# A change to a kernel

A Trainium2 kernel in Tile for eight cores. Each change is traced through the code before it is run; then its result is given, and at the end why.

## The inputs

From the reference program:

~~~python
kernel_name = 'mk_adj_resnorm_d2_adj_r2_3d3980'
~~~

The reference program's inputs, by name, type and shape, before any split over the cores:

~~~text
x: bfloat16 [64, 128, 128]
adj: bfloat16 [128, 128]
L0_gnn_W: bfloat16 [128, 384]
L1_gnn_Wg0: bfloat16 [128, 128]
L1_gnn_bg0: bfloat16 [128]
L1_gnn_Wg1: bfloat16 [128, 128]
L1_gnn_bg1: bfloat16 [128]
L1_gnn_Wih: bfloat16 [4, 512, 128]
L1_gnn_Whh: bfloat16 [4, 512, 128]
L1_gnn_bih: bfloat16 [4, 512]
L1_gnn_bhh: bfloat16 [4, 512]
~~~

## The kernel

This version passes the check below.

~~~python
import math
import concourse.bass as bass
from concourse import mybir
from concourse.masks import make_identity
BF = mybir.dt.bfloat16
F32 = mybir.dt.float32
ALU = mybir.AluOpType
ACTF = mybir.ActivationFunctionType
AX = mybir.AxisListType
GATE = [0, 1, 3, 2]
def input_shard_spec():
    return {"x": (("core_a", "core_b", "hbm"), None, None)}
def kernel(tc, ins, outs):
    nc = tc.nc
    P = 128
    NG, NB = 2, 4
    x, adj, W = ins["x"], ins["adj"], ins["L0_gnn_W"]
    Wg0, bg0 = ins["L1_gnn_Wg0"], ins["L1_gnn_bg0"]
    Wg1, bg1 = ins["L1_gnn_Wg1"], ins["L1_gnn_bg1"]
    Wih, Whh = ins["L1_gnn_Wih"], ins["L1_gnn_Whh"]
    bih, bhh = ins["L1_gnn_bih"], ins["L1_gnn_bhh"]
    out = outs[0]
    sc = 1.0 / math.sqrt(32.0)
    with (
        tc.sbuf_pool(name="const", bufs=1) as cp,
        tc.sbuf_pool(name="work", bufs=2) as wp,
        tc.psum_pool(name="ps", bufs=1) as pp,
        tc.tile_pool(name="dr", bufs=1, space=bass.MemoryType.DRAM) as dp,
    ):
        def bank(name):
            return pp.tile([P, 512], F32, name=name, tag="bank", bufs=8)
        def flat(ap):
            return ap.rearrange("p a b -> p (a b)")
        def over_b(ap):
            return ap.unsqueeze(1).to_broadcast([P, NB, P])
        xt = [cp.tile([P, NB, P], BF, name=f"x{g}") for g in range(NG)]
        adj_sb = cp.tile([P, P], BF, name="adj_sb")
        W_sb = cp.tile([P, 384], BF, name="W_sb")
        wg0 = cp.tile([P, P], BF, name="wg0")
        wg1 = cp.tile([P, P], BF, name="wg1")
        b0r = cp.tile([P, P], BF, name="b0r")
        b1r = cp.tile([P, P], BF, name="b1r")
        bias8 = cp.tile([P, 4, P], BF, name="bias8")
        wih_raw = cp.tile([P, 4, 4, P], BF, name="wih_raw")
        whh_raw = cp.tile([P, 3, 4, P], BF, name="whh_raw")
        def load_x(g):
            nc.sync.dma_start(out=xt[g][:], in_=x[NB * g:NB * g + NB].rearrange("b t f -> t b f"))
        load_x(0)
        nc.scalar.dma_start(out=W_sb[:], in_=W[:, :])
        nc.sync.dma_start(out=adj_sb[:], in_=adj[:, :])
        load_x(1)
        idf = cp.tile([P, P], F32, name="idf")
        make_identity(nc, idf[:])
        ident = cp.tile([P, P], BF, name="ident")
        nc.vector.tensor_copy(ident[:], idf[:])
        one = cp.tile([P, 1], F32, name="one")
        nc.vector.memset(one[:], 1.0)
        junk = cp.tile([P, 1], F32, name="junk")
        nc.scalar.activation(junk[:], one[:], ACTF.Ln)
        epsc = cp.tile([P, 1], F32, name="epsc")
        nc.vector.memset(epsc[:], 1e-5)
        onec = cp.tile([P, 1], BF, name="onec")
        nc.vector.memset(onec[:], 1.0)
        rs = cp.tile([P, P], BF, name="rs")
        rsb = cp.tile([P, NB, P], BF, name="rsb")
        E = cp.tile([P, 4, 256], BF, name="E")
        msel = cp.tile([P, 16, P], BF, name="msel")
        mTp = [cp.tile([P, P], BF, name=f"mTp{g}") for g in range(NG)]
        for t in (mTp[0], mTp[1]):
            nc.vector.memset(t[:], 0.0)
        vaug = []
        for g in range(NG):
            v = cp.tile([P, NB, 4, 33], BF, name=f"vaug{g}")
            nc.gpsimd.memset(v[:, :, :, 32:33], 1.0)
            vaug.append(v)
        nc.gpsimd.tensor_scalar(msel[:], idf[:, 0:16].unsqueeze(2).to_broadcast([P, 16, P]), -1.0, 0.0, ALU.mult, ALU.add)
        for t in (b0r, b1r, rs):
            nc.gpsimd.memset(t[:], 0.0)
        nc.gpsimd.memset(flat(bias8[:]), 0.0)
        nc.gpsimd.memset(flat(rsb[:]), 0.0)
        nc.scalar.dma_start(out=wg0[:], in_=Wg0[:, :])
        nc.scalar.dma_start(out=wg1[:], in_=Wg1[:, :])
        nc.sync.dma_start(out=wih_raw[:, 0:2], in_=Wih[0:2].rearrange("p (c r) k -> r p c k", r=P))
        nc.sync.dma_start(out=whh_raw[:], in_=Whh[1:4].rearrange("p (c r) k -> r p c k", r=P))
        nc.sync.dma_start(out=wih_raw[:, 2:4], in_=Wih[2:4].rearrange("p (c r) k -> r p c k", r=P))
        nc.sync.dma_start(out=b0r[0:1], in_=bg0[:].unsqueeze(0))
        nc.sync.dma_start(out=b1r[0:1], in_=bg1[:].unsqueeze(0))
        nc.sync.dma_start(out=bias8[0:4], in_=bih[:, :].rearrange("p (g h) -> g p h", g=4))
        nc.sync.dma_start(out=bias8[4:8], in_=bhh[:, :].rearrange("p (g h) -> g p h", g=4))
        mb = cp.tile([P, P], BF, name="mb")
        adjT = cp.tile([P, P], BF, name="adjT")
        mbT = cp.tile([P, P], BF, name="mbT")
        x1 = [cp.tile([P, NB, P], BF, name=f"x1_{g}") for g in range(NG)]
        x1w = [cp.tile([P, 4, P], BF, name=f"x1w{g}") for g in range(NG)]
        hT = [cp.tile([P, NB, P], BF, name=f"hT{g}") for g in range(NG)]
        def masks():
            nc.vector.tensor_scalar(mb[:], adj_sb[:], 0.0, -1e30, ALU.is_equal, ALU.mult)
            tp = bank("adjp")[:].bitcast(BF)
            nc.tensor.transpose(tp[:, 0:P], adj_sb[:], ident[:])
            nc.vector.tensor_copy(adjT[:], tp[:, 0:P])
            nc.vector.tensor_scalar(mbT[:], adjT[:], 0.0, -1e30, ALU.is_equal, ALU.mult)
        def project(g):
            tp = bank("tp")[:].bitcast(BF)
            for b in range(NB):
                nc.tensor.transpose(tp[:, P * b:P * b + P], xt[g][:, b], ident[:])
            xT = wp.tile([P, 512], BF, name="xT")
            nc.scalar.copy(xT[:], tp[:, 0:512])
            qkT = wp.tile([P, 2, NB, P], BF, name="qkT")
            for k in range(2):
                ps = bank("qk")
                nc.tensor.matmul(ps[:], W_sb[:, P * k:P * k + P], xT[:], start=True, stop=True)
                eng = nc.vector.tensor_copy if k == 0 else nc.scalar.copy
                eng(flat(qkT[:, k]), ps[:])
            vp = bank("vp")
            for b in range(NB):
                nc.tensor.matmul(vp[:, P * b:P * b + P], xT[:, P * b:P * b + P], W_sb[:, 256:384], start=(b == 0), stop=(b == NB - 1), skip_group_check=True)
            nc.scalar.copy(vaug[g][:, :, :, 0:32], vp[:].rearrange("p (b h d) -> p b h d", b=NB, h=4))
            return qkT
        def scores(qkT, k):
            Ss = [bank(f"S{h}") for h in range(4)]
            mask = mb if k == 0 else mbT
            for h in range(4):
                nc.tensor.matmul(Ss[h][:], ident[:], over_b(mask[:]), start=True, stop=False, skip_group_check=True)
            for b in range(NB):
                for h in range(4):
                    r = slice(32 * h, 32 * h + 32)
                    nc.tensor.matmul(Ss[h][:, P * b:P * b + P], qkT[r, k, b], qkT[r, 1 - k, b], start=False, stop=(k == 0 and b == NB - 1), skip_group_check=True)
            return Ss
        def row_max(g, Ss):
            m = wp.tile([P, 4, NB], BF, name="m")
            for h in range(4):
                nc.vector.reduce_max(m[:, h], Ss[h][:].rearrange("p (b t) -> p b t", b=NB), AX.X)
            mt = bank("mt")[:].bitcast(BF)
            nc.tensor.transpose(mt[0:16, 0:P], flat(m[:]), ident[:])
            nc.scalar.copy(mTp[g][0:16], mt[0:16, 0:P])
        def softmax_v(g, Ts):
            PT = wp.tile([P, 4, NB, P], BF, name="PT")
            for h in range(4):
                for b in range(NB):
                    nc.tensor.matmul(Ts[h][:, P * b:P * b + P], msel[:, 4 * h + b], mTp[g][:], start=False, stop=(b == NB - 1), skip_group_check=True)
                nc.scalar.activation(flat(PT[:, h]), Ts[h][:], ACTF.Exp, scale=sc)
            att = wp.tile([P, NB, 4, 32], BF, name="att")
            for a in range(2):
                pv = bank("pv")
                for b in range(2):
                    for h in range(4):
                        o = b * 132 + h * 33
                        nc.tensor.matmul(pv[:, o:o + 33], PT[:, h, 2 * a + b], vaug[g][:, 2 * a + b, h], start=(b == 0 and h == 0), stop=(b == 1 and h == 3), skip_group_check=True)
                pvv = pv[:, 0:264].rearrange("p (c d) -> p c d", d=33)
                rec = wp.tile([P, 8], F32, name="rec")
                nc.vector.reciprocal(rec[:], pvv[:, :, 32])
                nc.vector.tensor_tensor(att[:, 2 * a:2 * a + 2].rearrange("p b h d -> p (b h) d"), pvv[:, :, 0:32], rec[:].unsqueeze(2).to_broadcast([P, 8, 32]), ALU.mult)
            y = wp.tile([P, NB, P], BF, name="y")
            nc.vector.tensor_tensor(flat(y[:]), att[:].rearrange("p b h d -> p (b h d)"), flat(xt[g][:]), ALU.add)
            st = wp.tile([P, NB, 6], F32, name="st")
            mv = wp.tile([P, NB, 2], F32, name="mv")
            for b in range(NB):
                nc.vector.bn_stats(st[:, b], y[:, b])
            for b in range(NB):
                nc.vector.bn_aggr(mv[:, b], st[:, b])
            rstd = wp.tile([P, NB], F32, name="rstd")
            nc.scalar.activation(rstd[:], mv[:, :, 1], ACTF.Ln, bias=epsc[:])
            nc.scalar.activation(rstd[:], rstd[:], ACTF.Exp, scale=-0.5)
            for b in range(NB):
                nc.vector.tensor_scalar(x1[g][:, b], y[:, b], mv[:, b, 0:1], rstd[:, b:b + 1], ALU.subtract, ALU.mult)
        def bounce(g):
            xd = dp.tile([NB, P, P], BF, name=f"xd{g}")
            nc.sync.dma_start(out=xd[:].rearrange("b t f -> t b f"), in_=x1[g][:])
            nc.sync.dma_start(out=x1w[g][:], in_=xd[:].rearrange("b (k j) f -> (b k) j f", j=4))
        def gcn(g):
            z = bank("z")
            for b in range(NB):
                nc.tensor.matmul(z[:, P * b:P * b + P], x1[g][:, b], adjT[:], start=(b == 0), stop=(b == NB - 1), skip_group_check=True)
            zT = wp.tile([P, NB, P], BF, name="zT")
            nc.scalar.copy(flat(zT[:]), z[:])
            u = bank("u")
            nc.tensor.matmul(u[:], rs[:], over_b(b0r[:]), start=True, stop=False, skip_group_check=True)
            for b in range(NB):
                nc.tensor.matmul(u[:, P * b:P * b + P], zT[:, b], wg0[:], start=False, stop=(b == NB - 1), skip_group_check=True)
            h1 = wp.tile([P, NB, P], BF, name="h1")
            nc.vector.tensor_relu(flat(h1[:]), u[:])
            z2 = bank("z2")
            for b in range(NB):
                nc.tensor.matmul(z2[:, P * b:P * b + P], h1[:, b], adjT[:], start=(b == 0), stop=(b == NB - 1), skip_group_check=True)
            z2T = wp.tile([P, NB, P], BF, name="z2T")
            nc.scalar.copy(flat(z2T[:]), z2[:])
            u2 = bank("u2")
            nc.tensor.matmul(u2[:], b1r[:], flat(rsb[:]), start=True, stop=False)
            nc.tensor.matmul(u2[:], wg1[:], flat(z2T[:]), start=False, stop=True)
            nc.vector.tensor_relu(flat(hT[g][:]), u2[:])
        wihT, whhT = [None] * 4, [None] * 4
        def wtrans(src, name):
            w = cp.tile([P, 4, P], BF, name=name)
            psb = bank("wps")[:].bitcast(BF)
            for c in range(4):
                nc.tensor.transpose(psb[:, P * c:P * c + P], src[:, GATE[c]], ident[:])
            nc.scalar.copy(flat(w[:]), psb[:, 0:512])
            return w
        bcol = cp.tile([P, 4], F32, name="bcol")
        def late_consts():
            rp = bank("rp")
            nc.tensor.matmul(rp[0:1, 0:P], onec[:], adjT[:], start=True, stop=True)
            nc.vector.tensor_copy(rs[0:1], rp[0:1, 0:P])
            nc.scalar.copy(rsb[0:1], rp[0:1, 0:P].unsqueeze(1).to_broadcast([1, NB, P]))
            e8 = cp.tile([P, 4], BF, name="e8")
            nc.vector.tensor_add(e8[:], ident[:, 0:4], ident[:, 4:8])
            for c in range(4):
                nc.gpsimd.tensor_copy(E[:, c], e8[:, GATE[c]:GATE[c] + 1].to_broadcast([P, 256]))
            bp = bank("bp")
            for c in range(4):
                nc.tensor.matmul(bp[:, c:c + 1], bias8[:, 0], e8[:, GATE[c]:GATE[c] + 1], start=(c == 0), stop=(c == 3), skip_group_check=True)
            nc.vector.tensor_copy(bcol[:], bp[:, 0:4])
        qk0 = project(0)
        masks()
        S0 = scores(qk0, 0)
        row_max(0, S0)
        qk1 = project(1)
        T0 = scores(qk0, 1)
        softmax_v(0, T0)
        S1 = scores(qk1, 0)
        row_max(1, S1)
        T1 = scores(qk1, 1)
        late_consts()
        softmax_v(1, T1)
        gcn(0)
        for p in range(4):
            wihT[p] = wtrans(wih_raw[:, p], f"wihT{p}")
            if p:
                whhT[p] = wtrans(whh_raw[:, p - 1], f"whhT{p}")
        gcn(1)
        for g in range(NG):
            bounce(g)
        def first_layer(g):
            xs = flat(hT[g][:])
            act = {}
            for c in (0, 3, 2):
                ps = bank(f"p1_{c}")
                nc.tensor.matmul(ps[:], wihT[0][:, c], xs, start=True, stop=True)
                t = wp.tile([P, 512], BF, name=f"a1_{c}")
                nc.scalar.activation(t[:], ps[:], ACTF.Tanh if c == 3 else ACTF.Sigmoid, bias=bcol[:, c:c + 1])
                act[c] = t
            cn = wp.tile([P, 512], BF, name="c1")
            nc.vector.tensor_tensor(cn[:], act[0][:], act[3][:], ALU.mult)
            tcn = wp.tile([P, 512], BF, name="tc1")
            nc.scalar.activation(tcn[:], cn[:], ACTF.Tanh)
            nc.vector.tensor_tensor(xs, act[2][:], tcn[:], ALU.mult)
        def cell(p, xs, hprev, cprev, hout, shape):
            n = math.prod(shape)
            first = hprev is None
            use = [0, 2, 3] if first else [0, 1, 2, 3]
            per = 512 // n
            groups = [use[i:i + per] for i in range(0, len(use), per)]
            def view(t):
                return t.rearrange("p (b n) -> p b n", b=shape[0]) if len(shape) == 2 else t
            where = {}
            for gs in groups:
                ps = bank("G")
                step = gs[1] - gs[0] if len(gs) > 1 else 1
                if len(gs) == 3 and gs[2] - gs[1] != step:
                    runs = [gs[0:1], gs[1:3]]
                else:
                    runs = [gs]
                for i, run in enumerate(runs):
                    o = gs.index(run[0]) * n
                    st = run[1] - run[0] if len(run) > 1 else 1
                    nc.tensor.matmul(ps[:, o:o + len(run) * n].rearrange("p (a n) -> p a n", n=n), bias8[:, p],
                                     E[:, run[0]:run[-1] + 1:st, 0:n], start=(i == 0), stop=False, skip_group_check=True)
                for i, c in enumerate(gs):
                    where[c] = (ps, i * n)
                    nc.tensor.matmul(view(ps[:, i * n:i * n + n]), wihT[p][:, c], xs, start=False, stop=(first and i == len(gs) - 1), skip_group_check=True)
            if not first:
                for gs in groups:
                    for i, c in enumerate(gs):
                        ps, o = where[c]
                        nc.tensor.matmul(ps[:, o:o + n], whhT[p][:, c], hprev, start=False, stop=(i == len(gs) - 1), skip_group_check=True)
            val = {}
            for gs in groups:
                for func, run in ((ACTF.Sigmoid, [c for c in gs if c != 3]), (ACTF.Tanh, [c for c in gs if c == 3])):
                    if not run:
                        continue
                    ps, o = where[run[0]]
                    t = wp.tile([P, len(run) * n], BF, name="gate", tag=f"gate{run[0]}", bufs=4)
                    nc.scalar.activation(t[:], ps[:, o:o + len(run) * n], func)
                    for i, c in enumerate(run):
                        val[c] = t[:, i * n:i * n + n]
            c_new = wp.tile([P, n], BF, name="c_new", tag="c_new", bufs=4)
            if first:
                nc.vector.tensor_tensor(c_new[:], val[0], val[3], ALU.mult)
            else:
                a = wp.tile([P, n], BF, name="a", tag="a", bufs=4)
                nc.vector.tensor_tensor(a[:], val[1], cprev, ALU.mult)
                ig = wp.tile([P, n], BF, name="ig", tag="ig", bufs=4)
                nc.vector.tensor_tensor(ig[:], val[0], val[3], ALU.mult)
                nc.vector.tensor_tensor(c_new[:], a[:], ig[:], ALU.add)
            tcc = wp.tile([P, n], BF, name="tcc", tag="tcc", bufs=4)
            nc.scalar.activation(tcc[:], c_new[:], ACTF.Tanh)
            nc.vector.tensor_tensor(hout, view(val[2]), view(tcc[:]), ALU.mult)
            return c_new[:]
        def layer_steps(g, p):
            w = p + 1
            nw = P // w
            if P % w == 0:
                fl = hT[g][:].rearrange("p b (k j) -> p (b k) j", j=w)
                cols = [fl[:, :, j] for j in range(w)]
                shape = [NB * nw]
            else:
                v = hT[g][:, :, 0:nw * w].rearrange("p b (k j) -> p b k j", j=w)
                cols = [v[:, :, :, j] for j in range(w)]
                shape = [NB, nw]
            n = NB * nw
            h, c = None, None
            for s in range(w):
                if s == w - 1:
                    cell(p, cols[s], h, c, cols[s], shape)
                else:
                    hn = wp.tile([P, n], BF, name="hn", tag="hn", bufs=4)
                    dst = hn[:].rearrange("p (b n) -> p b n", b=NB) if len(shape) == 2 else hn[:]
                    c = cell(p, cols[s], h, c, dst, shape)
                    h = hn[:]
                yield
        for g in range(NG):
            first_layer(g)
        for p in range(1, 4):
            for _ in zip(*[layer_steps(g, p) for g in range(NG)]):
                pass
            if p == 2:
                mhalf = cp.tile([P, 4], F32, name="mhalf")
                nc.gpsimd.memset(mhalf[:], -0.5)
        def finish(g, j0, nj):
            fl = hT[g][:].rearrange("p b (k j) -> p (b k) j", j=4)
            yp = bank("yp")
            nc.tensor.matmul(yp[:, 0:nj * P], ident[:], flat(x1w[g][:, j0:j0 + nj]), start=True, stop=False, skip_group_check=True)
            for j in range(nj):
                nc.tensor.matmul(yp[:, P * j:P * j + P], fl[:, :, j0 + j], ident[:], start=False, stop=(j == nj - 1), skip_group_check=True)
            st = wp.tile([P, nj, 6], F32, name=f"st2_{nj}")
            mv = wp.tile([P, nj, 2], F32, name=f"mv2_{nj}")
            for j in range(nj):
                nc.vector.bn_stats(st[:, j], yp[:, P * j:P * j + P])
            for j in range(nj):
                nc.vector.bn_aggr(mv[:, j], st[:, j])
            rstd = wp.tile([P, nj], F32, name=f"rstd2_{nj}")
            nc.gpsimd.tensor_scalar_add(rstd[:], mv[:, :, 1], 1e-5)
            nc.gpsimd.tensor_tensor(rstd[:], rstd[:], mhalf[:, 0:nj], ALU.pow)
            o = wp.tile([P, nj * P], BF, name=f"o_{nj}")
            for j in range(nj):
                nc.vector.tensor_scalar(o[:, P * j:P * j + P], yp[:, P * j:P * j + P], mv[:, j, 0:1], rstd[:, j:j + 1], ALU.subtract, ALU.mult)
            every = cp.tile([P, 8, nj * P], BF, name=f"every{g}_{nj}")
            with tc.collective(replica_groups=[list(range(8))], shared_outs=[every[:]], sems=1) as cc:
                (recv,) = cc.sems
                inc = cc.remote_dma_broadcast_einops(every[:], o[:], remote_sem=recv, repeat="R p f -> S p R f")
                cc.wait_inc(recv, inc, acquire=[every[:]])
            dst = out[:, :, :].rearrange("(r q b) (k j) f -> q (b k) r j f", r=8, q=NG, j=4)[g]
            nc.sync.dma_start(out=dst[:, :, j0:j0 + nj].rearrange("p r j f -> p r (j f)"), in_=every[:])
        for g in range(NG):
            finish(g, 0, 3)
        for g in range(NG):
            finish(g, 3, 1)
~~~

## The check

Each version is built for the chip and then run in the instruction-level simulator with its race detector on. The run must end, and the outputs must be finite and agree with the reference within bounds. A version can fail by a data race, a semaphore race, a deadlock, NaN or inf, wrong values, a read of memory that it has not written, or a refusal by the build. The simulator fills memory that was never written with NaN and refuses most reads of bytes that still belong to an earlier tile. Tile gives a tile its slot at its first write; tiles of one tag take their slots in the order in which the code first writes them, while other ready work may be reordered; a deadlock over slots is found when the kernel is built.

## Change 1, to the kernel above

~~~diff
--- before.py
+++ after.py
@@ -1,6 +1,7 @@
 import math
 import concourse.bass as bass
 from concourse import mybir
+from concourse.libnrt import PhysicalAddress, get_dma_mask_from_physical, logical_to_physical_core_id
 from concourse.masks import make_identity
 BF = mybir.dt.bfloat16
 F32 = mybir.dt.float32
@@ -326,6 +327,18 @@
             if p == 2:
                 mhalf = cp.tile([P, 4], F32, name="mhalf")
                 nc.gpsimd.memset(mhalf[:], -0.5)
+        def gather(every, o):
+            with tc.collective(replica_groups=[list(range(8))], shared_outs=[every[:]], sems=1) as cc:
+                for arm in tc.SwitchCoreId([mybir.EngineType.Pool], n=256):
+                    def phys(rank):
+                        return logical_to_physical_core_id(arm.logical - arm.logical % 8 + rank, arm.node_id_4, trn_type="TRN2")
+                    me, root = arm.logical % 8, phys(0)
+                    to = PhysicalAddress.from_phys(root)
+                    cc.remote_dma(every[:, me], o[:], remote_sem=cc.sems[0], pid=to.pnc, routing_id=to.rid,
+                                  dma_engine_mask=get_dma_mask_from_physical(arm.pa.phys, root))
+                    if me == 0:
+                        n = sum(get_dma_mask_from_physical(phys(r), root).bit_count() for r in range(8))
+                        cc.wait_inc(cc.sems[0], n, acquire=[every[:]])
         def finish(g, j0, nj):
             fl = hT[g][:].rearrange("p b (k j) -> p (b k) j", j=4)
             yp = bank("yp")
@@ -345,10 +358,7 @@
             for j in range(nj):
                 nc.vector.tensor_scalar(o[:, P * j:P * j + P], yp[:, P * j:P * j + P], mv[:, j, 0:1], rstd[:, j:j + 1], ALU.subtract, ALU.mult)
             every = cp.tile([P, 8, nj * P], BF, name=f"every{g}_{nj}")
-            with tc.collective(replica_groups=[list(range(8))], shared_outs=[every[:]], sems=1) as cc:
-                (recv,) = cc.sems
-                inc = cc.remote_dma_broadcast_einops(every[:], o[:], remote_sem=recv, repeat="R p f -> S p R f")
-                cc.wait_inc(recv, inc, acquire=[every[:]])
+            gather(every, o)
             dst = out[:, :, :].rearrange("(r q b) (k j) f -> q (b k) r j f", r=8, q=NG, j=4)[g]
             nc.sync.dma_start(out=dst[:, :, j0:j0 + nj].rearrange("p r j f -> p r (j f)"), in_=every[:])
         for g in range(NG):
~~~

### Trace

1. The hunks, in order.
 - Hunk 1 imports `PhysicalAddress`, `get_dma_mask_from_physical` and `logical_to_physical_core_id`. It touches no buffer.
 - Hunk 2 adds `gather(every, o)`: one collective over ranks 0..7 with one semaphore and `shared_outs=[every[:]]`, a switch on the core id for the Pool engine with `n=256`, one `cc.remote_dma` per arm, and a wait only in arms with `me == 0`.
 - Hunk 3 removes `remote_dma_broadcast_einops` and its unconditional `cc.wait_inc(recv, inc, acquire=[every[:]])`, and calls `gather(every, o)` instead. The `dst` line and the final `nc.sync.dma_start` keep their text.
 - No PSUM bank, pool tag or tile shape is altered.

2. Names. `arm.logical`, `arm.node_id_4` and `arm.pa.phys` come from the switch. `phys(rank)` uses `arm.logical - arm.logical % 8 + rank`, so for logical core 0 the eight ranks are 0..7, for core 5 the base is 5 - 5 = 0, and for core 7 it is also 0. `root = phys(0)` is the same physical core in all eight arms that run. The signatures of the imported helpers are not in the printed lines, so nothing is concluded about them.

3. Shapes. `every` is `[P, 8, nj * P]`, so `every[:, me]` is `[128, nj*128]`. `o` is `[P, nj * P]`.
 - With `nj = 3` both are [128, 384] bf16, 768 bytes per partition.
 - With `nj = 1` both are [128, 128], 256 bytes per partition.
 - `me` runs 0, 3, 7 for the first, a middle and the last core, always inside the axis of 8. The operands agree and both are SBUF, which a DMA may reach.

4. Is `o` overwritten while a remote DMA still reads it? The tags are `o_3` and `o_1` in `wp` with `bufs=2`. The calls are `finish(0, 0, 3)`, `finish(1, 0, 3)`, `finish(0, 3, 1)`, `finish(1, 3, 1)`. That is two writes of each tag into two slots, so no slot is taken a second time. No third `o_3` or `o_1` exists, and the question closes there.

5. Do two senders hit the same bytes on the root? Sender 0 writes slice 0, sender 3 slice 3, sender 7 slice 7. For `nj = 3` these are bytes 0..767, 2304..3071 and 5376..6143 of the 6144-byte row. They are disjoint. The four tiles `every0_3`, `every1_3`, `every0_1`, `every1_1` have separate names in `cp`, so two rounds do not share a destination either.

6. Does core 0 wait for all eight? The wait is `n = sum(get_dma_mask_from_physical(phys(r), root).bit_count() for r in range(8))`, and each sender's mask is `get_dma_mask_from_physical(arm.pa.phys, root)`. For sender r, `arm.pa.phys` should equal `phys(r)`, so the sum covers each sender's mask once, core 0's own transfer included.
 The Trainium skill states in "DMA: Bandwidth & Descriptors" that each participating SDMA engine's last descriptor gives a strongly ordered +1 after that engine's data, and that only the full count means all data landed. A sum over mask bits fits one increment per engine. Whether `cc.remote_dma` posts exactly one per mask bit lies in lines left out. On the printed arithmetic, one threshold for the full total cannot be met by a subset of the senders.

7. Does any core hang? Cores 1..7 execute no `wait_inc`, so they have nothing to stall on inside `gather` beyond what the collective itself inserts. Core 0 receives from all eight arms, since the `cc.remote_dma` line stands outside `if me == 0`. No cycle is seen.

8. What arrives in `every` on cores 1..7? The removed call was a broadcast: `repeat="R p f -> S p R f"` sent every rank's `o` to each S, so each core's eight slices were filled. The removed wait then stood on every core.
 In the new code every destination is `pid=to.pnc, routing_id=to.rid`, with `to` built from `root`. Core 3's trip: `me = 3`, destination core 0, slice 3. Core 7's trip: `me = 7`, destination core 0, slice 7. Core 0's own trip: destination core 0, slice 0. No send has core 1, 2, ..., 7 as its destination. Their local `every` receives 0 of 8 slices.

9. Does another line fill `every` on cores 1..7? Its only mentions are `every = cp.tile(...)`, the `gather` call and the final DMA's source. There is no memset and no local copy of `o` into `every[:, me]`. Naming it in `shared_outs` declares it as an output but moves no bytes. Even a core's own slice is sent to the root instead of being kept.

10. Do cores 1..7 read it? Yes. After `gather` returns, `nc.sync.dma_start(out=dst[:, :, j0:j0 + nj].rearrange("p r j f -> p r (j f)"), in_=every[:])` stands in `finish`, outside the switch and outside `if me == 0`. All eight cores run it, four times each. On core 3 the first trip copies 128 x 8 x 384 bf16 elements that no one wrote.
 `cp` has `bufs=1` and each `every` has its own name, so the bytes are fresh rather than those of an earlier tile. The refusal for another tile's bytes therefore does not apply; the fill for never-written memory does, and that fill is NaN. A plain DMA copies it to `out`.

11. Could `out` on cores 1..7 be harmless? `dst` is `out` with `r=8`, the full result of all ranks, and the printed `input_shard_spec` shards only `x`. No printed line says that only core 0's `out` is compared, and none makes `out` one buffer common to the cores. If it were common, NaN from the seven others would contend with core 0's store. Only a comparison limited to core 0, left out here, would hide the fault.

12. Weighing. The count on the root and the slices hold together, and no slot is reused. The certain fault on every schedule is that seven cores store an `every` tile that received nothing, so their `out` should be wholly NaN. The cause is a read of never-written memory; with the stated NaN fill it is expected to show first as NaN, with an explicit refusal of the read as the next possibility. The residual chance of a pass rests on only the root's output being examined.

Verdict before the run: it produces NaN or inf (chance of passing: 22 in 100).

### Result

The version read memory that it had not written, or went out of bounds.

~~~text
concourse.bass_interp.WorkerFailure: Worker process crashed during simulation: 6 (exit code 1), 7 (exit code 1)
Worker 6 raised RuntimeError: Attempt to read data for sbuf tensor every0_3_1034 (id: 202) accessed memory that's uninitialized
(The other workers' errors are in this exception's `raised`, and on stderr.)
~~~

## Why change 1 failed

Another version passed the same check. Against the failing version:

~~~diff
--- before.py
+++ after.py
@@ -327,19 +327,19 @@
             if p == 2:
                 mhalf = cp.tile([P, 4], F32, name="mhalf")
                 nc.gpsimd.memset(mhalf[:], -0.5)
-        def gather(every, o):
-            with tc.collective(replica_groups=[list(range(8))], shared_outs=[every[:]], sems=1) as cc:
-                for arm in tc.SwitchCoreId([mybir.EngineType.Pool], n=256):
-                    def phys(rank):
-                        return logical_to_physical_core_id(arm.logical - arm.logical % 8 + rank, arm.node_id_4, trn_type="TRN2")
-                    me, root = arm.logical % 8, phys(0)
-                    to = PhysicalAddress.from_phys(root)
-                    cc.remote_dma(every[:, me], o[:], remote_sem=cc.sems[0], pid=to.pnc, routing_id=to.rid,
-                                  dma_engine_mask=get_dma_mask_from_physical(arm.pa.phys, root))
-                    if me == 0:
-                        n = sum(get_dma_mask_from_physical(phys(r), root).bit_count() for r in range(8))
-                        cc.wait_inc(cc.sems[0], n, acquire=[every[:]])
-        def finish(g, j0, nj):
+        def gather(cc, sem, every, o, dst):
+            for arm in tc.SwitchCoreId([mybir.EngineType.Pool, mybir.EngineType.SP], n=256):
+                def phys(rank):
+                    return logical_to_physical_core_id(arm.logical - arm.logical % 8 + rank, arm.node_id_4, trn_type="TRN2")
+                me, root = arm.logical % 8, phys(0)
+                to = PhysicalAddress.from_phys(root)
+                cc.remote_dma(every[:, me], o[:], remote_sem=sem, pid=to.pnc, routing_id=to.rid,
+                              dma_engine_mask=get_dma_mask_from_physical(arm.pa.phys, root))
+                if me == 0:
+                    n = sum(get_dma_mask_from_physical(phys(r), root).bit_count() for r in range(8))
+                    cc.wait_inc(sem, n, acquire=[every[:]])
+                    nc.sync.dma_start(out=dst, in_=every[:])
+        def finish(cc, sem, every, g, j0, nj):
             fl = hT[g][:].rearrange("p b (k j) -> p (b k) j", j=4)
             yp = bank("yp")
             nc.tensor.matmul(yp[:, 0:nj * P], ident[:], flat(x1w[g][:, j0:j0 + nj]), start=True, stop=False, skip_group_check=True)
@@ -357,11 +357,10 @@
             o = wp.tile([P, nj * P], BF, name=f"o_{nj}")
             for j in range(nj):
                 nc.vector.tensor_scalar(o[:, P * j:P * j + P], yp[:, P * j:P * j + P], mv[:, j, 0:1], rstd[:, j:j + 1], ALU.subtract, ALU.mult)
-            every = cp.tile([P, 8, nj * P], BF, name=f"every{g}_{nj}")
-            gather(every, o)
             dst = out[:, :, :].rearrange("(r q b) (k j) f -> q (b k) r j f", r=8, q=NG, j=4)[g]
-            nc.sync.dma_start(out=dst[:, :, j0:j0 + nj].rearrange("p r j f -> p r (j f)"), in_=every[:])
-        for g in range(NG):
-            finish(g, 0, 3)
-        for g in range(NG):
-            finish(g, 3, 1)
+            gather(cc, sem, every, o, dst[:, :, j0:j0 + nj].rearrange("p r j f -> p r (j f)"))
+        jobs = [(g, j0, nj) for j0, nj in ((0, 3), (3, 1)) for g in range(NG)]
+        every = [cp.tile([P, 8, nj * P], BF, name=f"every{g}_{nj}") for g, j0, nj in jobs]
+        with tc.collective(replica_groups=[list(range(8))], shared_outs=[e[:] for e in every], sems=4) as cc:
+            for i, job in enumerate(jobs):
+                finish(cc, cc.sems[i], every[i], *job)
~~~

The rule comes from the message together with the stated check: a plain DMA's read of SBUF bytes that were never written is refused.

Every send in `gather` goes to `to = PhysicalAddress.from_phys(root)`, and `root = phys(0)`. Core 0's `every0_3` therefore receives 8 slices, while those of cores 1 to 7 receive 0 and have no other writer.

The store `nc.sync.dma_start(out=dst..., in_=every[:])` stands after the switch, so all eight cores run it. The `me == 0` arm announces `n`; a dependent after the join uses the largest total over the arms, and the join pads the other arms up to it. Cores 1 to 7 are thus released without any arrival, and the first job, `finish(0, 0, 3)`, reads empty `every0_3`. The message names workers 6 and 7; that the other non-root cores would fail alike is likely, not shown.

The same store stood in the original kernel, where the broadcast filled `every` on each core.

Hunk 1 puts the store inside `if me == 0` and adds `mybir.EngineType.SP` to the switch; hunk 2 removes the unconditional store. Non-root cores then no longer read `every`, a cure. The single collective with `sems=4` is likely not needed against this fault.

On a chip, cores 1 to 7 would store stale SBUF into `out`. Whether that harms depends on whose `out` counts.

The trace in hindsight. The cause was right, but the predicted symptom was wrong: NaN was put first, and the run refused the read. Steps 8 to 10 decided the cause.

Step 10 is false in "A plain DMA copies it to `out`": the fill is NaN as stated, but the DMA was refused as uninitialized. Step 12 is false in "their `out` should be wholly NaN" and in "expected to show first as NaN" for the same reason.

Step 11 is false in "Only a comparison limited to core 0 ... would hide the fault", and step 12 in "residual chance of a pass": the read fails before any comparison.

Step 6's one increment per mask bit rested on left-out lines; the passing version uses the same sum. No second fault was named.

To carry over. When a broadcast becomes a gather to one root, check that every later read of the gathered tile runs on the root only, because a store left after the core switch runs on all cores. A wait announced in the root's arm does not show that data arrived elsewhere.
